# GAT edge pass: attention scores accumulated in PSUM and copied to SBUF once per chunk, the weight columns moved to another PSUM bank, and a new ScalarE/VectorE split of the row weighting

A Trainium2 kernel in raw Bass, reviewed for correctness before it was run.

## The reference

~~~python
import numpy as np
import jax
import jax.numpy as jnp
def _softmax(x, axis=-1):
    return jax.nn.softmax(x, axis=axis)
def _gelu(x):
    return jax.nn.gelu(x, approximate=True)
def _silu(x):
    return jax.nn.silu(x)
def _sigmoid(x):
    return jax.nn.sigmoid(x)
def _layernorm(x, axis=-1, eps=1e-05):
    m = jnp.mean(x, axis=axis, keepdims=True)
    v = jnp.var(x, axis=axis, keepdims=True)
    return (x - m) / jnp.sqrt(v + eps)
def _scatter_add(tgt, idx, src, axis=0):
    return tgt.at[idx].add(src)
def _segment_sum(src, seg, n):
    return jax.ops.segment_sum(src, seg, n)
kernel_name = 'mk_gnn_preln_d2_gnn_r16_51bd5f'
def setup_inputs(seed: int=0):
    np.random.seed(seed)
    _w = jnp.asarray
    def _rec_inputs():
        import jax
        import jax.numpy as jnp
        _gk = jax.random.key(seed)
        x = -0.0005121 + 1.001 * jax.random.normal(jax.random.fold_in(_gk, 1), (6250, 128), jnp.float32)
        src = jax.random.randint(jax.random.fold_in(_gk, 2), (100000,), 0, 6250, jnp.int32)
        dst = jnp.minimum((6250 * jax.random.uniform(jax.random.fold_in(_gk, 3), (100000,)) ** 2.0).astype(jnp.int32), 99999)
        _o = jnp.argsort(dst, stable=True)
        src = src[_o]
        dst = dst[_o]
        return (x, src, dst)
    x, src, dst = _rec_inputs()
    def _L0_gnn_setup():
        import jax, jax.numpy as jnp
        import numpy as np
        N = 25000
        E = 25000
        D = 128
        H = 3
        NEG_SLOPE = 0.2
        BN_EPS = 1e-05
        def _gatv2(x, edge_index, Wl, bl, Wr, br, att, bias):
            n = x.shape[0]
            h, d = att.shape
            loops = jnp.arange(n)
            src = jnp.concatenate([edge_index[0], loops])
            dst = jnp.concatenate([edge_index[1], loops])
            xl = (x @ Wl + bl).reshape(n, h, d)
            xr = (x @ Wr + br).reshape(n, h, d)
            e = jax.nn.leaky_relu(xl[src] + xr[dst], NEG_SLOPE)
            score = jnp.einsum('ehd,hd->eh', e, att)
            m = jax.ops.segment_max(score, dst, num_segments=n)
            ex = jnp.exp(score - m[dst])
            denom = jax.ops.segment_sum(ex, dst, num_segments=n)
            alpha = ex / denom[dst]
            out = jax.ops.segment_sum(alpha[:, :, None] * xl[src], dst, num_segments=n)
            return out.reshape(n, h * d) + bias
        def _batchnorm(x, gamma, beta):
            mu = jnp.mean(x, axis=0)
            var = jnp.var(x, axis=0)
            return gamma * (x - mu) * jax.lax.rsqrt(var + BN_EPS) + beta
        key = jax.random.key(seed)
        ks = iter(jax.random.split(key, 32))
        s = 0.1
        p = {}
        p['x'] = jax.random.normal(next(ks), (N, D), jnp.float32)
        p['edge_index'] = jax.random.randint(next(ks), (2, E), 0, N, jnp.int64)
        for i in (1, 2):
            p[f'Wl{i}'] = s * jax.random.normal(next(ks), (D, H * D), jnp.float32)
            p[f'bl{i}'] = jnp.zeros((H * D,), jnp.float32)
            p[f'Wr{i}'] = s * jax.random.normal(next(ks), (D, H * D), jnp.float32)
            p[f'br{i}'] = jnp.zeros((H * D,), jnp.float32)
            p[f'att{i}'] = s * jax.random.normal(next(ks), (H, D), jnp.float32)
            p[f'bc{i}'] = jnp.zeros((H * D,), jnp.float32)
            p[f'g{i}'] = jnp.ones((D,), jnp.float32)
            p[f'be{i}'] = jnp.zeros((D,), jnp.float32)
        p['W1'] = s * jax.random.normal(next(ks), (H * D, D), jnp.float32)
        p['b1'] = jnp.zeros((D,), jnp.float32)
        p['W2'] = s * jax.random.normal(next(ks), (2 * H * D, D), jnp.float32)
        p['b2'] = jnp.zeros((D,), jnp.float32)
        return p
    _L0_gnn_all = _L0_gnn_setup()
    _L0_gnn_in = {k: v for k, v in _L0_gnn_all.items() if k in ('Wl1', 'bl1', 'Wr1', 'br1', 'att1', 'bc1', 'g1', 'be1', 'Wl2', 'bl2', 'Wr2', 'br2', 'att2', 'bc2', 'g2', 'be2', 'W1', 'b1', 'W2', 'b2')}
    del _L0_gnn_all
    def _L1_gnn_setup():
        import jax, jax.numpy as jnp
        import numpy as np
        N_NODES = 3125
        N_EDGES = 50000
        D_MODEL = 128
        N_HEAD = 8
        key = jax.random.key(seed)
        k1, k2, k3, k4, k5 = jax.random.split(key, 5)
        scale = 1.0 / np.sqrt(D_MODEL)
        return {'embeds': jax.random.normal(k1, (N_NODES, D_MODEL), dtype=jnp.float32), 'edge_index': jax.random.randint(k2, (2, N_EDGES), 0, N_NODES, dtype=jnp.int64), 'qTrans': jax.random.normal(k3, (D_MODEL, D_MODEL), dtype=jnp.float32) * scale, 'kTrans': jax.random.normal(k4, (D_MODEL, D_MODEL), dtype=jnp.float32) * scale, 'vTrans': jax.random.normal(k5, (D_MODEL, D_MODEL), dtype=jnp.float32) * scale, 'ln_scale': jnp.ones((D_MODEL,), dtype=jnp.float32), 'ln_bias': jnp.zeros((D_MODEL,), dtype=jnp.float32)}
    _L1_gnn_all = _L1_gnn_setup()
    _L1_gnn_in = {k: v for k, v in _L1_gnn_all.items() if k in ('qTrans', 'kTrans', 'vTrans', 'ln_scale', 'ln_bias')}
    del _L1_gnn_all
    return {'x': x, 'src': src, 'dst': dst, 'L0_gnn_Wl1': _L0_gnn_in['Wl1'], 'L0_gnn_bl1': _L0_gnn_in['bl1'], 'L0_gnn_Wr1': _L0_gnn_in['Wr1'], 'L0_gnn_br1': _L0_gnn_in['br1'], 'L0_gnn_att1': _L0_gnn_in['att1'], 'L0_gnn_bc1': _L0_gnn_in['bc1'], 'L0_gnn_g1': _L0_gnn_in['g1'], 'L0_gnn_be1': _L0_gnn_in['be1'], 'L0_gnn_Wl2': _L0_gnn_in['Wl2'], 'L0_gnn_bl2': _L0_gnn_in['bl2'], 'L0_gnn_Wr2': _L0_gnn_in['Wr2'], 'L0_gnn_br2': _L0_gnn_in['br2'], 'L0_gnn_att2': _L0_gnn_in['att2'], 'L0_gnn_bc2': _L0_gnn_in['bc2'], 'L0_gnn_g2': _L0_gnn_in['g2'], 'L0_gnn_be2': _L0_gnn_in['be2'], 'L0_gnn_W1': _L0_gnn_in['W1'], 'L0_gnn_b1': _L0_gnn_in['b1'], 'L0_gnn_W2': _L0_gnn_in['W2'], 'L0_gnn_b2': _L0_gnn_in['b2'], 'L1_gnn_qTrans': _L1_gnn_in['qTrans'], 'L1_gnn_kTrans': _L1_gnn_in['kTrans'], 'L1_gnn_vTrans': _L1_gnn_in['vTrans'], 'L1_gnn_ln_scale': _L1_gnn_in['ln_scale'], 'L1_gnn_ln_bias': _L1_gnn_in['ln_bias']}
def reference(x, src, dst, L0_gnn_Wl1, L0_gnn_bl1, L0_gnn_Wr1, L0_gnn_br1, L0_gnn_att1, L0_gnn_bc1, L0_gnn_g1, L0_gnn_be1, L0_gnn_Wl2, L0_gnn_bl2, L0_gnn_Wr2, L0_gnn_br2, L0_gnn_att2, L0_gnn_bc2, L0_gnn_g2, L0_gnn_be2, L0_gnn_W1, L0_gnn_b1, L0_gnn_W2, L0_gnn_b2, L1_gnn_qTrans, L1_gnn_kTrans, L1_gnn_vTrans, L1_gnn_ln_scale, L1_gnn_ln_bias):
    import jax
    import jax.numpy as jnp
    def _L0_gnn_ref(x, edge_index, Wl1, bl1, Wr1, br1, att1, bc1, g1, be1, Wl2, bl2, Wr2, br2, att2, bc2, g2, be2, W1, b1, W2, b2):
        import jax, jax.numpy as jnp
        import numpy as np
        N = 25000
        E = 25000
        D = 128
        H = 3
        NEG_SLOPE = 0.2
        BN_EPS = 1e-05
        def _gatv2(x, edge_index, Wl, bl, Wr, br, att, bias):
            n = x.shape[0]
            h, d = att.shape
            loops = jnp.arange(n)
            src = jnp.concatenate([edge_index[0], loops])
            dst = jnp.concatenate([edge_index[1], loops])
            xl = (x @ Wl + bl).reshape(n, h, d)
            xr = (x @ Wr + br).reshape(n, h, d)
            e = jax.nn.leaky_relu(xl[src] + xr[dst], NEG_SLOPE)
            score = jnp.einsum('ehd,hd->eh', e, att)
            m = jax.ops.segment_max(score, dst, num_segments=n)
            ex = jnp.exp(score - m[dst])
            denom = jax.ops.segment_sum(ex, dst, num_segments=n)
            alpha = ex / denom[dst]
            out = jax.ops.segment_sum(alpha[:, :, None] * xl[src], dst, num_segments=n)
            return out.reshape(n, h * d) + bias
        def _batchnorm(x, gamma, beta):
            mu = jnp.mean(x, axis=0)
            var = jnp.var(x, axis=0)
            return gamma * (x - mu) * jax.lax.rsqrt(var + BN_EPS) + beta
        x_in = _gatv2(x, edge_index, Wl1, bl1, Wr1, br1, att1, bc1)
        h = _batchnorm(x_in @ W1 + b1, g1, be1)
        h = jax.nn.relu(h)
        h2 = _gatv2(h, edge_index, Wl2, bl2, Wr2, br2, att2, bc2)
        out = jnp.concatenate([h2, x_in], axis=1) @ W2 + b2
        out = _batchnorm(out, g2, be2)
        return jax.nn.relu(out)
    def _L1_gnn_ref(embeds, edge_index, qTrans, kTrans, vTrans, ln_scale, ln_bias):
        import jax, jax.numpy as jnp
        import numpy as np
        N_NODES = 3125
        N_EDGES = 50000
        D_MODEL = 128
        N_HEAD = 8
        rows = edge_index[0]
        cols = edge_index[1]
        n, d = embeds.shape
        e = rows.shape[0]
        h = N_HEAD
        hd = d // h
        rowEmbeds = embeds[rows]
        colEmbeds = embeds[cols]
        q = (rowEmbeds @ qTrans).reshape(e, h, hd)
        k = (colEmbeds @ kTrans).reshape(e, h, hd)
        v = (colEmbeds @ vTrans).reshape(e, h, hd)
        att = jnp.einsum('ehd,ehd->eh', q, k)
        att = jnp.clip(att, -10.0, 10.0)
        expAtt = jnp.exp(att)
        attNorm = jax.ops.segment_sum(expAtt, rows, num_segments=n)[rows]
        att = expAtt / (attNorm + 1e-08)
        resEdges = (att[:, :, None] * v).reshape(e, d)
        res = jax.ops.segment_sum(resEdges, rows, num_segments=n)
        res = res + embeds
        mu = jnp.mean(res, axis=-1, keepdims=True)
        var = jnp.var(res, axis=-1, keepdims=True)
        out = (res - mu) * jax.lax.rsqrt(var + 1e-06) * ln_scale + ln_bias
        return out
    edge_index = jnp.stack([src, dst])
    h = jnp.maximum(_layernorm(x, axis=-1), 0.0)
    x = x + _L0_gnn_ref(h, edge_index, L0_gnn_Wl1, L0_gnn_bl1, L0_gnn_Wr1, L0_gnn_br1, L0_gnn_att1, L0_gnn_bc1, L0_gnn_g1, L0_gnn_be1, L0_gnn_Wl2, L0_gnn_bl2, L0_gnn_Wr2, L0_gnn_br2, L0_gnn_att2, L0_gnn_bc2, L0_gnn_g2, L0_gnn_be2, L0_gnn_W1, L0_gnn_b1, L0_gnn_W2, L0_gnn_b2)
    h = jnp.maximum(_layernorm(x, axis=-1), 0.0)
    x = x + _L1_gnn_ref(h, edge_index, L1_gnn_qTrans, L1_gnn_kTrans, L1_gnn_vTrans, L1_gnn_ln_scale, L1_gnn_ln_bias)
    return x
_drawn_inputs = setup_inputs
def setup_inputs(seed=0):
    import zlib
    import numpy as np
    out = dict(_drawn_inputs(seed))
    spreads = {'L0_gnn_bl1': (0.0, 0.39),
     'L0_gnn_br1': (0.0, 0.342),
     'L0_gnn_bc1': (0.0, 0.8),
     'L0_gnn_g1': (1.0, 0.2),
     'L0_gnn_be1': (0.0, 0.1),
     'L0_gnn_bl2': (0.0, 0.581),
     'L0_gnn_br2': (0.0, 0.531),
     'L0_gnn_bc2': (0.0, 0.8),
     'L0_gnn_g2': (1.0, 0.2),
     'L0_gnn_be2': (0.0, 0.1),
     'L0_gnn_b1': (0.0, 0.8),
     'L0_gnn_b2': (0.0, 0.8),
     'L1_gnn_ln_scale': (1.0, 0.2),
     'L1_gnn_ln_bias': (0.0, 0.1)}
    factors = {}
    for name, (base, spread) in spreads.items():
        noise = np.random.default_rng([zlib.crc32(name.encode()), seed]).standard_normal(out[name].shape)
        drawn = base * np.exp(spread * noise) if base else spread * noise
        out[name] = jnp.asarray(drawn.astype(out[name].dtype))
    for name, factor in factors.items():
        out[name] = (out[name] * factor).astype(out[name].dtype)
    return out
~~~

## The kernel before

This version passed the check below.

Parts that the change does not touch are left out, as marked.

~~~python
from contextlib import ExitStack
import concourse.bass as bass
from concourse import mybir
F32 = mybir.dt.float32
BF16 = mybir.dt.bfloat16
F16 = mybir.dt.float16
I32 = mybir.dt.int32
ALU = mybir.AluOpType
ACT = mybir.ActivationFunctionType
AX_X = mybir.AxisListType.X
PE, DVE = mybir.EngineType.PE, mybir.EngineType.DVE
ds = bass.ds
P = 128
N, D = 6250, 128
E = 100000
H = 3
HD = H * D
DW = D + 2
HE = H * DW
NB = -(-N // P)
NPAD = NB * P
TAIL = N - (NB - 1) * P
EC = 125
COLS = E // EC
CU = 8
RROWS = COLS // CU
DEEP = 16
MOVE = 8
PAD_KEY = 16384
SLOTROW = 1024
TG = SLOTROW // P
TILES = P * TG
SLOTS = TILES * P
G = 4
GS = 2
GROUPS = -(-((E + N + NB * (GS * P - 1)) // (GS * P)) // 16) * 16
T_DST = GROUPS * GS
CT = 16
CG = CT // GS
CROW = CT + 1
CR = H * CROW
SPARE = NB * HE
MIDDLE = T_DST * P // 2
T_SRC = -(-((E + NB * (P - 1)) // P) // (2 * G)) * 2 * G
assert max(T_DST, T_SRC) <= TILES and GROUPS <= 512
BLOCK_BITS = 6
assert NB <= 1 << BLOCK_BITS and G * BLOCK_BITS <= 24 and TILES % G == 0
LH = 8
KV = 2 * D
VW = D + LH
BIG = 3.0e38
SLOPE = 0.2
NODE_W = max((NB + 1) * HE, 2 * NPAD + NB * VW)
WORK_W = 14200
# ... lines 55 to 99 left out
class Core:
    def __init__(self, nc, ctx):
        self.nc, self.ctx = nc, ctx
        def sb(name, shape, dt):
            return ctx.enter_context(nc.sbuf_tensor(name, shape, dt))
# ... lines 105 to 128 left out
        self.psum = ctx.enter_context(nc.psum_tensor("bank", [P, 8 * 512], F32))
        self.bank = [self.psum[:, i * 512:(i + 1) * 512] for i in range(8)]
        def dram(name, shape, dt):
            return nc.dram_tensor(name, shape, dt, kind="Internal").ap()
# ... lines 133 to 143 left out
    def sem(self, name):
        s = self.nc.alloc_semaphore(name)
        self.passing.append(s)
        return s
    def gather_sem(self, name):
        return self.ctx.enter_context(self.nc.semaphore(name))
    def recycle(self):
# ... lines 151 to 155 left out
        for s in self.passing:
            self.nc.release_semaphore(s)
# ... lines 158 to 195 left out
def sort_by_dst(k, io, beside):
    nc = k.nc
    cut = Carver(k.node)
    HALF = CU // 2
# ... lines 200 to 207 left out
    CLASSES = 2 * HALF
# ... lines 209 to 216 left out
    W = HALF * NB
# ... lines 218 to 235 left out
    with nc.Block() as block:
# ... lines 237 to 244 left out
        def _(dve):
# ... lines 246 to 253 left out
            for n, name in enumerate(("dst", "src")):
                for half in range(2):
                    dve.wait_ge(turned, 2 * n + half + 1)
                    dst = key[name].rearrange("p (r g) -> p g r", g=CU)[:, 4 * half:4 * half + 4, :]
                    do(nc.vector.tensor_copy(dst, k.bank[2 * n + half][0:EC, 0:4 * RROWS].rearrange("p (g r) -> p g r", g=4)))
# ... lines 259 to 267 left out
        def _(pe):
            for n, name in enumerate(("dst", "src")):
                pe.wait_ge(rows_ready, n + 1)
                for half in range(2):
                    for g in range(4):
                        c = (4 * half + g) * EC
                        last = nc.tensor.transpose(k.bank[2 * n + half][0:EC, g * RROWS:(g + 1) * RROWS],
                                                   rows[name][:, c:c + EC], k.ident[0:RROWS, 0:RROWS])
                    last.then_inc(turned, 1)
    oh_ready = [k.sem(f"h_ready{s}") for s in range(2)]
    oh_free, blank = [k.sem(f"h_free{s}") for s in range(2)], k.sem("h_blank")
    counts = k.bank[0][:, 0:2 * W]
    halves = COLS // HALF
    HU = 8
# ... lines 282 to 313 left out
    with nc.Block() as block:
        @block.vector
        def _(dve):
# ... lines 317 to 324 left out
            do(nc.vector.memset(middle_row, float(MIDDLE)))
            dve.wait_ge(summed, 1)
            block_tiles(k, do, k.bank[1][:, 0:NB], tot_i, tiles_f, tend, tbase, blk_f, blk_i, junk, GS)
            nc.vector.tensor_copy(blk_i, blk_f).then_inc(blk_ready, 1)
# ... lines 329 to 341 left out
        def _(pe):
            pe.wait_ge(cnt_ready, 1)
            nc.tensor.matmul(k.bank[1][:, 0:NB], k.ones[:, :], cnt, start=True, stop=True)
            nc.tensor.matmul(k.bank[2][:, 0:NB], k.upper[:, :], cnt, start=True, stop=True).then_inc(summed, 1)
        @block.sync
        def _(sp):
# ... lines 348 to 364 left out
    R = CU
    with nc.Block() as block:
# ... lines 367 to 383 left out
        def _(act):
            def round_table(j, s):
# ... lines 386 to 388 left out
                else:
                    act.wait_ge(inited, s + 1)
                nc.scalar.copy(coarse[s % 2], run[s % 2]).then_inc(coarse_set, 1)
            def keep_rows(j, s):
                h = R * j + s
                act.wait_ge(matched, h + 1)
                if later(h, 2):
                    act.wait_ge(looked, h - 1)
                nc.scalar.copy(oh_lo[s % 2].rearrange("p u m -> p (u m)"), flip[s % 2]).then_inc(lo_set, 1)
            def mark_earlier(j, s):
                h = R * j + s
# ... lines 400 to 539 left out
class SortBySrc:
# ... lines 541 to 575 left out
    def count(self, act):
        for b in range(NB):
            if b >= 2:
                act.wait_ge(self.counted, b - 1)
            self.one_hot(act, b, b, self.oh[b % 2], accum_out=self.lane[:, b:b + 1]).then_inc(self.counted, 1)
    def on_scalar(self, act, read, steps):
        act.wait_ge(read, steps)
# ... lines 583 to 589 left out
    def on_vector(self, dve):
        k, nc, rank = self.k, self.k.nc, self.rank
        do = Order(dve, self.order)
        dve.wait_ge(self.summed, 1)
        block_tiles(k, do, k.bank[2][:, 0:NB], self.tot_i, self.tiles_f, self.tend, self.tbase, self.blk_f, self.blk_i,
                    self.junk)
# ... lines 596 to 610 left out
    def on_tensor(self, pe):
# ... lines 612 to 614 left out
        nc.tensor.matmul(k.bank[2][0:EC, NB:2 * NB], k.upper[0:EC, 0:EC], self.lane, start=True,
                         stop=True).then_inc(self.summed, 1)
        for b in range(NB):
            pe.wait_ge(self.term_ready, b + 1)
# ... lines 619 to 627 left out
    def permute(self):
# ... lines 629 to 639 left out
        def on_vector(dve):
# ... lines 641 to 683 left out
            for n, row in enumerate(rows):
                t = min(P, T_SRC - n * P)
                dve.wait_ge(turned, n // 4 + 1)
                nc.vector.tensor_copy(row[0:t, :], k.bank[4 + n // 4][0:t, n % 4 * P:(n % 4 + 1) * P]).then_inc(rows_set, 1)
        def on_tensor(pe):
# ... lines 689 to 704 left out
            for n in range(len(rows)):
# ... lines 706 to 708 left out
                if n % 4 == 3 or n == len(rows) - 1:
                    last.then_inc(turned, 1)
        def on_scalar(act):
            def scale(j, s, c):
# ... lines 713 to 729 left out
def slot_tables(k, rec, block_dram, gathered, key, tag):
# ... lines 731 to 748 left out
    with nc.Block() as block:
# ... lines 750 to 766 left out
        def _(dve):
# ... lines 768 to 813 left out
            for n, col in enumerate((k.gather_col, k.lo_col)):
                for half, (g0, g1) in enumerate(((0, 4), (4, TG))):
                    dve.wait_ge(turned, 2 * n + half + 1)
                    out = col[:, :].rearrange("p (t g) -> p g t", g=TG)[:, g0:g1, :]
                    ps = k.bank[2 * n + half][:, 0:(g1 - g0) * P].rearrange("p (g t) -> p g t", t=P)
                    do(nc.vector.tensor_copy(out, ps))
        @block.tensor
        def _(pe):
            pe.wait_ge(rows_ready, 1)
            for n, rows in enumerate((node_f, lo_f)):
                for half, (g0, g1) in enumerate(((0, 4), (4, TG))):
                    for g in range(g0, g1):
                        last = nc.tensor.transpose(k.bank[2 * n + half][:, (g - g0) * P:(g - g0 + 1) * P],
                                                   rows[:, g * P:(g + 1) * P], k.ident[:, :])
                    last.then_inc(turned, 1)
            pe.wait_ge(stay_set, 1)
            nc.tensor.matmul(k.bank[4][:, 0:GROUPS], k.ones[0:1, :], stay, start=True, stop=True).then_inc(spread, 1)
# ... lines 831 to 861 left out
def norm_parts(k, work, x, rows, scratch, load, tag):
# ... lines 863 to 875 left out
    def on_scalar(act):
# ... lines 877 to 881 left out
        def relu(j, s):
            if reused(j):
                act.wait_ge(turned[s], j)
            nc.scalar.activation(stage[s], rows[:, ds((2 * j + s) * P, P)], ACT.Relu).then_inc(staged[s], 1)
        pipeline(act, NB, [(0, relu)])
    def on_tensor(pe):
        def turn(j, s):
            pe.wait_ge(staged[s], j + 1)
            if reused(j):
                pe.wait_ge(kept[s], j)
            nc.tensor.transpose(k.bank[s][:, 0:P], stage[s], k.ident[:, :]).then_inc(turned[s], 1)
        pipeline(pe, NB, [(0, turn)])
    def on_vector(dve):
# ... lines 895 to 900 left out
        def keep(j, s):
            dve.wait_ge(turned[s], j + 1)
            nc.vector.tensor_copy(k.hT[:, ds((2 * j + s) * P, P)], k.bank[s][:, 0:P]).then_inc(kept[s], 1)
        pipeline(dve, NB, [(0, keep)])
# ... lines 905 to 911 left out
def table_parts(k, gathered_w, local_ws, gather_w, local_w, table, local, bias_rows, att, tag, relu=None):
# ... lines 913 to 955 left out
    def on_scalar(act):
        def take(j, s):
# ... lines 958 to 960 left out
            if relu is None:
                nc.scalar.copy(stage[s], rows).then_inc(staged[s], 1)
            else:
                nc.scalar.activation(stage[s], rows, ACT.Relu, bias=relu[1], scale=relu[0]).then_inc(staged[s], 1)
        def copy(j, s):
            act.wait_ge(done[s], j + 1)
            if reused(j):
                act.wait_ge(stored[s], 16 * j)
            nc.scalar.copy(out[s], k.bank[s][:, 0:gather_w]).then_inc(copied[s], 1)
        pipeline(act, NB, [(1, take), (0, copy)])
    def on_vector(dve):
# ... lines 972 to 983 left out
        def keep(j, s):
            dve.wait_ge(done[s], j + 1)
            to = local[:, ds((2 * j + s) * local_w, local_w)]
            if bias_rows:
                nc.vector.tensor_tensor(to, k.bank[2 + s][:, 0:local_w], bias[0], ALU.add).then_inc(kept[s], 1)
            else:
                nc.vector.tensor_copy(to, k.bank[2 + s][:, 0:local_w]).then_inc(kept[s], 1)
        pipeline(dve, NB, [(0, keep)])
    return on_sync, on_scalar, on_tensor, on_vector
def node_tables(k, *parts):
    on_sync, on_scalar, on_tensor, on_vector = table_parts(k, *parts)
    with k.nc.Block() as block:
        block.sync(on_sync)
        block.scalar(on_scalar)
        block.tensor(on_tensor)
        block.vector(on_vector)
def gat_edges(k, att, tag):
    nc = k.nc
    groups, U = GROUPS, 2 * CG
    V = 4
    W = GS * HE
    cut = Carver(k.wide)
    ring = cut(U * W)
    ring4 = ring.rearrange("p (t h w) -> p t h w", h=H, w=DW)
    z = [cut(W) for _ in range(V)]
    pick = [cut(2 * GS * P) for _ in range(2)]
    place = [cut(GS * P) for _ in range(2)]
    lo_bc = [cut(GS * P, BF16) for _ in range(2)]
    index = [cut(CT, I32) for _ in range(2)]
    att_w = cut(HE)
    score = [cut(CR) for _ in range(2)]
    gate = [cut(4 * P, F32, CR) for _ in range(2)]
    rowgate = [cut(2 * CR, F32, 1) for _ in range(2)]
    fwd, bwd, local, peak, shift, ex = (cut(P, F32, CR) for _ in range(6))
    ends, cfwd, cbwd = cut(CR + 1, F32, 1), cut(CR + 1, F32, 1), cut(CR + 1, F32, 1)
    drop, fade = cut(H, F32, 1), cut(H, F32, 1)
    first = [cut(1) for _ in range(2)]
    fade_col = [cut(H) for _ in range(2)]
    pair = [k.psum[:, s * 1024:(s + 1) * 1024].rearrange("p (u c) -> p u c", u=GS) for s in range(2)]
    sums_in = [k.bank[4 + s][:, 0:HE] for s in range(2)]
    rows_in = k.bank[6][0:CR, 0:P]
    ends_in = [k.bank[6][0:1, 128 + 64 * d:128 + 64 * d + CR] for d in range(2)]
    init_in = [k.bank[6][0:CR, 256 + d:257 + d] for d in range(2)]
    cols_in = k.bank[7][:, 0:CR]
    fade_in = k.bank[7][:, 64:64 + H]
    by_chunk = lambda v: v.rearrange("o (h t) -> o h t", t=CROW)
    gathered = [k.gather_sem(f"a{tag}_gathered{s}") for s in range(U)]
    index_set, lo_ready, gate_set = ([k.sem(f"a{tag}_{n}{s}") for s in range(2)] for n in ("index", "lo", "gate"))
    names = ("loaded", "order", "preset", "picked", "looked", "added", "weighed", "reduced", "placed", "weighted",
             "byvec", "summed", "acced", "fixed")
    (loaded, order, preset, picked, looked, added, weighed, reduced, placed, weighted, byvec, summed, acced,
     fixed) = (k.sem(f"a{tag}_{n}") for n in names)
    names = ("turned", "scanned", "endsT", "seq", "carried", "carryT", "m1", "dropped", "m2", "shifted", "exped", "back",
             "weights", "faded", "lane", "dimmed")
    (turned, scanned, endsT, seq_set, carried, carryT, m1_set, dropped, m2_set, shifted, exped, back, weights, faded,
     lane_set, dimmed) = (k.sem(f"a{tag}_{n}") for n in names)
    def chunk(j, s):
        return 2 * j + s // CG
    with nc.Block() as block:
        @block.gpsimd
        def _(pool):
            def gather(j, s):
                g = U * j + s
                pool.wait_ge(index_set[s // CG], 16 * j + 16)
                if reused(j):
                    pool.wait_ge(summed, g - U + 1)
                pool.nop(nofuse=True)
                for u in range(GS):
                    at = s * W + u * HE
                    n = s % CG * GS + u
                    pool.indirect_dma_start(ring[:, at:at + HE], None, k.xl,
                                            bass.IndirectOffsetOnAxis(ap=index[s // CG][:, n:n + 1], axis=0)
                                            ).then_inc(gathered[s], 16)
            pipeline(pool, groups, [(0, gather)], U)
        @block.sync
        def _(sp):
            sp.dma_start(by_head(att_w)[:, :, 0:D], att.rearrange("h d -> (h d)").partition_broadcast(P)
                         .rearrange("p (h d) -> p h d", h=H)).then_inc(loaded, 16)
            sp.wait_ge(preset, 1)
            def load_index(j, s):
                if s % CG:
                    return
                if reused(j):
                    for n in range(s, s + CG):
                        sp.wait_ge(gathered[n], 16 * GS * j)
                        sp.nop(nofuse=True)
                sp.dma_start(index[s // CG], k.gather_col[:, ds(chunk(j, s) * CT, CT)]).then_inc(index_set[s // CG], 16)
            def load_keys(j, s):
# ... lines 1072 to 1074 left out
                if later(g, 4):
                    sp.wait_ge(picked, CG * j + s // 2 - 1)
                    sp.nop(nofuse=True)
                sp.dma_start(lo_bc[s // 2 % 2], k.lo_slot[ds(g * (GS * P), 2 * GS * P)].partition_broadcast(P)
                             ).then_inc(lo_ready[s // 2 % 2], 16)
            def load_gates(j, s):
                if s % CG:
                    return
                n = s // CG
                if reused(j):
                    sp.wait_ge(shifted, chunk(j, s) - 1)
                    sp.nop(nofuse=True)
                for h in range(H):
                    sp.dma_start(gate[n][h * CROW:h * CROW + CT, :], k.gates[ds(chunk(j, s) * CT, CT), :]
                                 ).then_inc(gate_set[n], 16)
                    for d in range(2):
                        at = d * CR + h * CROW + 1 - d
                        sp.dma_start(rowgate[n][0:1, at:at + CT], k.rowgates[d:d + 1, ds(chunk(j, s) * CT, CT)]
                                     ).then_inc(gate_set[n], 16)
            pipeline(sp, groups, [(12, load_index), (8, load_keys), (0, load_gates)], U)
        @block.tensor
        def _(pe):
            def look(j, s):
                g = U * j + s
                if s % 2 == 0:
                    pe.wait_ge(picked, CG * j + s // 2 + 1)
                if later(g, 2):
                    pe.wait_ge(added, g - 1)
                columns = k.nc.values_load_multi_w_load_instructions(
                    k.from_col[0:1, ds(g, 1)], engines=(PE,), min_val=0, max_val=(NB - 1) * HE,
                    skip_runtime_bounds_check_because="every block was limited to NB - 1 before it was multiplied")[1]
                for u in range(GS):
                    c = (s % 2 * GS + u) * P
                    last = nc.tensor.matmul(pair[s % 2][:, u, 0:HE], pick[s // 2 % 2][:, c:c + P],
                                            k.node[:, ds(columns[0], HE)], start=True, stop=True)
                last.then_inc(looked, 1)
            def sums(j, s):
                g = U * j + s
                pe.wait_ge(placed, g + 1)
                pe.wait_ge(weighted, g + 1)
                pe.wait_ge(byvec, CG * j + s // 2 + 1)
                if later(g, 2):
                    pe.wait_ge(acced, g - 1)
                for u in range(GS):
                    at = s * W + u * HE
                    last = nc.tensor.matmul(sums_in[s % 2], place[s % 2][:, u * P:(u + 1) * P], ring[:, at:at + HE],
                                            start=u == 0, stop=u == GS - 1)
                last.then_inc(summed, 1)
            def turn(j, s):
                if s % CG != CG - 1:
                    return
                c = chunk(j, s)
                pe.wait_ge(reduced, U * j + s + 1)
                if later(c):
                    pe.wait_ge(shifted, c)
                pe.nop(nofuse=True)
                nc.tensor.transpose(rows_in, score[s // CG], k.ident[:, :]).then_inc(turned, 1)
            def turn_ends(j, s):
                if s % CG != CG - 1:
                    return
                pe.wait_ge(scanned, chunk(j, s) + 1)
                pe.nop(nofuse=True)
                nc.tensor.transpose(ends_in[0], fwd[:, P - 1:P], k.ident[0:CR, 0:CR])
                nc.tensor.transpose(ends_in[1], bwd[:, 0:1], k.ident[0:CR, 0:CR]).then_inc(endsT, 1)
            def turn_carry(j, s):
                if s % CG != CG - 1:
                    return
                pe.wait_ge(carried, chunk(j, s) + 1)
                pe.nop(nofuse=True)
                nc.tensor.transpose(init_in[0], cfwd[:, 0:CR], k.ident[0:1, 0:1])
                nc.tensor.transpose(init_in[1], cbwd[:, 1:CR + 1], k.ident[0:1, 0:1]).then_inc(carryT, 1)
            def turn_back(j, s):
                if s % CG != CG - 1:
                    return
                c = chunk(j, s)
                pe.wait_ge(exped, c + 1)
                if later(c):
                    pe.wait_ge(weights, c)
                pe.nop(nofuse=True)
                nc.tensor.transpose(cols_in, ex, k.ident[0:CR, 0:CR])
                nc.tensor.matmul(fade_in, k.ones[0:1, :], fade, start=True, stop=True).then_inc(back, 1)
            pipeline(pe, groups, [(-2, turn), (2, look), (-2, turn_ends), (-12, sums), (-2, turn_carry), (-3, turn_back)], U)
        @block.scalar
        def _(act):
            def exps(j, s):
                if s % CG != CG - 1:
                    return
                c = chunk(j, s)
                act.wait_ge(shifted, c + 1)
                act.wait_ge(dropped, c + 1)
                if later(c):
                    act.wait_ge(back, c)
                nc.scalar.activation(ex, shift, ACT.Exp)
                nc.scalar.activation(fade, drop, ACT.Exp).then_inc(exped, 1)
            def weight(j, s):
                act.wait_ge(weights, chunk(j, s) + 1)
                for u in range(GS):
                    for h in range(H - 1 if s % 2 == 0 else H):
                        row = ring4[:, s * GS + u, h, :]
                        last = nc.scalar.activation(row[:, 0:D], row[:, 0:D], ACT.Copy, scale=row[:, D:D + 1])
                last.then_inc(weighted, 1)
            def reduce(j, s):
                g = U * j + s
                c = chunk(j, s)
                act.wait_ge(weighed, g + 1)
                if s % CG == 0:
                    if later(c, 2):
                        act.wait_ge(turned, c - 1)
                    else:
                        act.wait_ge(preset, 1)
                for u in range(GS):
                    for h in range(H):
                        at = z[s % V][:, u * HE + h * DW:u * HE + (h + 1) * DW]
                        to = h * CROW + s % CG * GS + u
                        last = nc.scalar.activation(at, at, ACT.Copy, accum_out=score[s // CG][:, to:to + 1])
                last.then_inc(reduced, 1)
            pipeline(act, groups, [(-3, exps), (-11, weight), (0, reduce)], U)
        @block.vector
        def _(dve):
            do = Order(dve, order)
            spare = k.node[:, SPARE:SPARE + HE]
            do(nc.vector.memset(spare, 0.0))
            for n in range(2):
                do(nc.vector.memset(score[n], 0.0))
                do(nc.vector.memset(gate[n], 0.0))
                do(nc.vector.memset(rowgate[n], -BIG))
            do(nc.vector.memset(ends, 0.0))
            do(nc.vector.memset(cfwd, -BIG))
            nc.vector.memset(cbwd, 0.0).then_inc(preset, 1)
            dve.wait_ge(preset, 1)
            dve.wait_ge(loaded, 16)
            do(nc.vector.tensor_scalar(by_head(att_w)[:, :, 0:D], by_head(att_w)[:, :, 0:D], 1.0 - SLOPE, None, ALU.mult))
            do(nc.vector.memset(by_head(att_w)[:, :, D:D + 1], SLOPE))
            do(nc.vector.memset(by_head(att_w)[:, :, D + 1:D + 2], -SLOPE))
            def picks(j, s):
                if s % 2:
                    return
                g = U * j + s
                dve.wait_ge(lo_ready[s // 2 % 2], 16 * (4 * j + s // 4) + 16)
                if later(g, 4):
                    dve.wait_ge(looked, g - 2)
                nc.vector.tensor_scalar(pick[s // 2 % 2], lo_bc[s // 2 % 2], k.part_f[:, 0:1], None, ALU.is_equal
                                        ).then_inc(picked, 1)
            def first_lane(j, s):
                if s % CG:
                    return
                dve.wait_ge(picked, CG * j + s // 2 + 1)
                nc.vector.tensor_copy(first[s // CG], pick[s // 2 % 2][:, 0:1]).then_inc(lane_set, 1)
            def add(j, s):
                g = U * j + s
                dve.wait_ge(gathered[s], 16 * GS * j + 16 * GS)
                dve.wait_ge(looked, g + 1)
                if later(g, V):
                    dve.wait_ge(reduced, g - V + 1)
                nc.vector.tensor_tensor(z[s % V].rearrange("p (u e) -> p u e", u=GS), pair[s % 2][:, :, 0:HE],
                                        ring[:, s * W:(s + 1) * W].rearrange("p (u e) -> p u e", u=GS), ALU.add
                                        ).then_inc(added, 1)
            def weigh(j, s):
                g = U * j + s
                dve.wait_ge(added, g + 1)
                zu = z[s % V].rearrange("p (u e) -> p u e", u=GS)
                nc.vector.scalar_tensor_tensor(out=zu, in0=zu, scalar=0.0, in1=att_w.unsqueeze(1).to_broadcast([P, GS, HE]),
                                               op0=ALU.max, op1=ALU.mult).then_inc(weighed, 1)
            def places(j, s):
                g = U * j + s
                if later(g, 2):
                    dve.wait_ge(summed, g - 1)
                key_rows(k, place[s % 2], k.lo_col, g * GS, GS).then_inc(placed, 1)
            def weight(j, s):
                if s % 2:
                    return
                dve.wait_ge(weights, chunk(j, s) + 1)
                rows = ring4[:, s * GS:(s + 1) * GS, H - 1, :]
                nc.vector.tensor_tensor(rows[:, :, 0:D], rows[:, :, 0:D], rows[:, :, D:D + 1].to_broadcast([P, GS, D]),
                                        ALU.mult).then_inc(byvec, 1)
            into = []
            def add_up(j, s):
                g = U * j + s
                at_start = not later(g)
                if s % 4 == 3 or at_start:
                    n = 3 if at_start else 4 if not isinstance(g, int) or g + 4 <= groups else groups - g
                    into[:] = [None] * at_start + list(k.nc.values_load_multi_w_load_instructions(
                        k.into_col[0:1, ds(g, n)], engines=(DVE,), min_val=0, max_val=SPARE,
                        skip_runtime_bounds_check_because="a column of a block or of the spare block")[1])
                to = into[(s - 3) % 4]
                dve.wait_ge(summed, g + 1)
                if later(g):
                    dve.wait_ge(acced, g)
                if s % CG == 0:
                    dve.wait_ge(faded, chunk(j, s) + 1)
                    for h in range(H):
                        last = nc.vector.scalar_tensor_tensor(
                            out=k.node[:, h * DW:][:, ds(to, DW)], in0=spare[:, h * DW:(h + 1) * DW],
                            scalar=fade_col[s // CG][:, h:h + 1], in1=sums_in[s % 2][:, h * DW:(h + 1) * DW],
                            op0=ALU.mult, op1=ALU.add)
                else:
                    last = nc.vector.scalar_tensor_tensor(
                        out=k.node[:, ds(to, HE)], in0=spare, scalar=k.stays[:, ds(g, 1)], in1=sums_in[s % 2],
                        op0=ALU.mult, op1=ALU.add)
                last.then_inc(acced, 1)
            def scans(j, s):
                if s % CG != CG - 1:
                    return
                n = s // CG
                dve.wait_ge(turned, chunk(j, s) + 1)
                dve.wait_ge(gate_set[n], 16 * 9 * j + 16 * 9)
                nc.vector.tensor_tensor_scan(fwd, gate[n][:, 0:P], rows_in, -BIG, ALU.add, ALU.max)
                nc.vector.tensor_tensor_scan(bwd[:, ::-1], gate[n][:, 2 * P:3 * P][:, ::-1], rows_in[:, ::-1], -BIG, ALU.add,
                                             ALU.max).then_inc(scanned, 1)
            def sequence(j, s):
# ... lines 1285 to 1288 left out
                nc.vector.tensor_tensor(local, fwd, bwd, ALU.max)
                nc.vector.tensor_copy(by_chunk(ends[:, 0:CR])[:, :, 0:1], by_chunk(cfwd[:, 0:CR])[:, :, CT:CT + 1])
                dve.wait_ge(endsT, c + 1)
                nc.vector.tensor_copy(by_chunk(ends[:, 1:CR + 1])[:, :, 0:CT], by_chunk(ends_in[0])[:, :, 0:CT]
                                      ).then_inc(seq_set, 1)
            def carry(j, s):
# ... lines 1295 to 1301 left out
            def spread_fwd(j, s):
# ... lines 1303 to 1306 left out
                nc.vector.scalar_tensor_tensor(out=drop, in0=by_chunk(ends[:, 0:CR])[:, :, 0], scalar=gate[n][0:1, 0:1],
                                               in1=by_chunk(cbwd[:, 0:CR])[:, :, 0], op0=ALU.subtract, op1=ALU.subtract
                                               ).then_inc(fixed, 1)
                dve.wait_ge(carryT, c + 1)
                nc.vector.scalar_tensor_tensor(out=peak, in0=gate[n][:, P:2 * P], scalar=init_in[0], in1=local,
                                               op0=ALU.add, op1=ALU.max).then_inc(m1_set, 1)
            def spread_bwd(j, s):
                if s % CG != CG - 1:
                    return
                n, c = s // CG, chunk(j, s)
                dve.wait_ge(fixed, c + 1)
                nc.vector.tensor_scalar(drop, drop, 0.0, None, ALU.min).then_inc(dropped, 1)
                dve.wait_ge(m1_set, c + 1)
# ... lines 1320 to 1329 left out
            def spread_weights(j, s):
# ... lines 1331 to 1334 left out
                rows = ring4[:, n * CT:(n + 1) * CT, :, D]
                nc.vector.tensor_copy(rows, cols_in.rearrange("p (h t) -> p t h", t=CROW)[:, 0:CT, :]).then_inc(weights, 1)
                dve.wait_ge(lane_set, c + 1)
                nc.vector.tensor_scalar(fade_col[n], fade_in, -1.0, first[n], ALU.add, ALU.mult).then_inc(dimmed, 1)
                dve.wait_ge(dimmed, c + 1)
                nc.vector.tensor_scalar(fade_col[n], fade_col[n], 1.0, k.stays[:, ds(chunk(j, s) * CG, 1)], ALU.add, ALU.mult
                                        ).then_inc(faded, 1)
# ... lines 1342 to 1348 left out
def node_layer(k, row_biases, mats, outs, tag):
    nc = k.nc
    cut = Carver(k.work)
    M = len(mats)
# ... lines 1353 to 1363 left out
    with nc.Block() as block:
# ... lines 1365 to 1373 left out
        def _(pe):
            pe.wait_ge(loaded, 16 * n_loads)
            def turn(j, s):
# ... lines 1377 to 1379 left out
                for h in range(H):
                    last = nc.tensor.transpose(k.bank[s][:, h * P:(h + 1) * P], rows[s][:, h * P:(h + 1) * P], k.ident[:, :])
                last.then_inc(turned[s], 1)
            def products(j, s):
                pe.wait_ge(copied[s], j + 1)
# ... lines 1385 to 1393 left out
        def _(act):
            def copy(j, s):
                act.wait_ge(turned[s], j + 1)
                if reused(j):
                    act.wait_ge(done[s], j)
                nc.scalar.copy(turned_rows[s], k.bank[s][:, 0:HD]).then_inc(copied[s], 1)
            pipeline(act, NB, [(0, copy)])
        @block.vector
        def _(dve):
# ... lines 1403 to 1408 left out
            def biased(j, s):
                if reused(j):
                    dve.wait_ge(turned[s], j)
                b = 2 * j + s
                for h in range(H):
# ... lines 1414 to 1431 left out
def batch_norm(k, y, gamma, beta, scale, shift, tag, early=None):
    nc = k.nc
    cut = Carver(k.work[:, 0:400])
    CH = 250
# ... lines 1436 to 1479 left out
def residual_tables(k, io, scale, shift, x_loaded, h, q_area):
# ... lines 1481 to 1494 left out
    with nc.Block() as block:
# ... lines 1496 to 1506 left out
        def _(act):
            for b in range(NB):
                if b >= 4:
                    act.wait_ge(turned, b - 3)
                nc.scalar.activation(stage[b % 4], k.y2[:, at(b)], ACT.Relu, bias=shift, scale=scale).then_inc(staged, 1)
            act.wait_ge(var_set, 1)
            nc.scalar.activation(rstd, rstd, ACT.Sqrt).then_inc(rooted, 1)
            act.wait_ge(shifted, 1)
            for t in range(NB + 3):
# ... lines 1516 to 1519 left out
                if b >= 0:
                    act.wait_ge(done, b + 1)
                    if b >= 4:
                        act.wait_ge(stored[b % 4], 16 * (b // 4))
                    nc.scalar.copy(out[b % 4], k.bank[2 + b % 3][:, 0:KV]).then_inc(copied, 1)
        @block.tensor
        def _(pe):
            for b in range(NB):
                pe.wait_ge(staged, b + 1)
                if b >= 4:
                    pe.wait_ge(kept, b - 3)
                nc.tensor.transpose(k.bank[b % 4][:, 0:P], stage[b % 4], k.ident[:, :]).then_inc(turned, 1)
            pe.wait_ge(weights, 48)
            for t in range(NB + 2):
# ... lines 1534 to 1548 left out
        def _(dve):
            do = Order(dve, order)
            dve.wait_ge(x_loaded, 32)
            for t in range(NB + 2):
                if t < NB:
                    dve.wait_ge(turned, t + 1)
                    nc.vector.tensor_tensor(k.y2[:, at(t)], k.bank[t % 4][:, 0:P], k.hT[:, at(t)], ALU.add).then_inc(kept, 1)
                if 0 <= t - 1 < NB:
# ... lines 1557 to 1581 left out
def edge_attention(k, q_area, acc):
    nc = k.nc
    groups = T_SRC // G
    U, B = 8, 8
# ... lines 1586 to 1603 left out
    with nc.Block() as block:
# ... lines 1605 to 1629 left out
        def _(pe):
# ... lines 1631 to 1641 left out
            def sums(j, s):
# ... lines 1643 to 1646 left out
                for u in range(G):
                    last = nc.tensor.matmul(total[s % 2][u], place[s % 2][:, u * P:(u + 1) * P],
                                            wv[s % 2][:, u * VW:(u + 1) * VW], start=True, stop=True)
                last.then_inc(summed, 1)
            pipeline(pe, groups, [(5, look), (1, sums)], U)
        @block.scalar
        def _(act):
            def weights(j, s):
                g = U * j + s
                act.wait_ge(clipped, g + 1)
                if later(g, 2):
                    act.wait_ge(summed, g - 1)
                nc.scalar.activation(w4[s % 2][:, :, D:VW], att[s % 2].rearrange("p (u h) -> p u h", u=G),
                                     ACT.Exp).then_inc(exped, 1)
# ... lines 1661 to 1673 left out
        def _(dve):
# ... lines 1675 to 1700 left out
            def places(j, s, g):
                if later(g, 2):
                    dve.wait_ge(summed, g - 1)
                key_rows(k, place[s % 2], k.lo_src, snapped(dve, g * G), G)
            def weigh(j, s, g):
# ... lines 1706 to 1711 left out
            def find_columns(j, s, g):
                if s % 4 == 0:
                    columns[:] = tile_columns(k, DVE, acc_col, g * G, 4 * G, VW)
                dve.wait_ge(summed, g + 1)
            def add(u):
                def fn(j, s, g):
                    if u > 0 or later(g):
                        dve.wait_ge(added, g * G + u)
                    to = acc[:, ds(columns[s % 4 * G + u], VW)]
                    nc.vector.tensor_tensor(to, to, total[s % 2][u], ALU.add).then_inc(added, 1)
                return fn
            pipeline(dve, groups, [(3, multiply), (0, find_columns), (0, add(0)), (3, reduce), (0, add(1)),
                                   (2, places), (0, add(2)), (3, clip), (0, add(3)), (2, weigh)], U, True)
def finish(k, io, acc, h, x, scratch):
    nc = k.nc
    cut = Carver(k.work)
    CB = 7
# ... lines 1729 to 1789 left out
def program(nc, io):
    with ExitStack() as ctx:
        k = Core(nc, ctx)
        g = {n: io[f"L0_gnn_{n}"] for n in ("bl1", "bc1", "g1", "be1", "bl2", "bc2", "g2", "be2", "W1", "b1", "W2", "b2")}
        scale = ctx.enter_context(nc.sbuf_tensor("bn_scale", [P, 1], F32))
        shift = ctx.enter_context(nc.sbuf_tensor("bn_shift", [P, 1], F32))
# ... lines 1796 to 1812 left out
_INS = ["x", "src", "dst"] + [f"L0_gnn_{n}" for n in (
    "Wl1", "bl1", "Wr1", "br1", "att1", "bc1", "g1", "be1", "Wl2", "bl2", "Wr2", "br2", "att2", "bc2", "g2", "be2",
    "W1", "b1", "W2", "b2")] + [f"L1_gnn_{n}" for n in ("qTrans", "kTrans", "vTrans", "ln_scale", "ln_bias")]
def kernel(**inputs):
# ... lines 1817 to 1821 left out
    for name in _INS:
        a = np.ascontiguousarray(inputs[name])
        arrays[f"in_{name}"] = a
        io[name] = nc.dram_tensor(f"in_{name}", a.shape, mybir.dt.from_np(a.dtype), kind="ExternalInput").ap()
    io["out"] = nc.dram_tensor("out_0", (N, D), F32, kind="ExternalOutput").ap()
# ... lines 1827 to 1830 left out
~~~

## The change

ScalarE now drops each per-tile score sum into a PSUM column, which it reaches faster than SBUF, and copies the finished chunk of scores to SBUF once for the TensorE transpose. Bank 7 is given over to these sums, so the transposed weights and the fade row move to free columns of bank 6, and the next chunk's transpose waits until VectorE has read them. VectorE also gives up half of its share of the row weighting: it scales one head in one group out of four instead of one out of two, and ScalarE scales the rest.

~~~diff
--- before.py
+++ after.py
@@ -1023,17 +1023,18 @@
     sums_in = [k.bank[4 + s][:, 0:HE] for s in range(2)]
     rows_in = k.bank[6][0:CR, 0:P]
     ends_in = [k.bank[6][0:1, 128 + 64 * d:128 + 64 * d + CR] for d in range(2)]
     init_in = [k.bank[6][0:CR, 256 + d:257 + d] for d in range(2)]
-    cols_in = k.bank[7][:, 0:CR]
-    fade_in = k.bank[7][:, 64:64 + H]
+    score_in = [k.bank[7][:, 128 + 64 * n:128 + 64 * n + CR] for n in range(2)]
+    cols_in = k.bank[6][:, 384:384 + CR]
+    fade_in = k.bank[6][:, 448:448 + H]
     by_chunk = lambda v: v.rearrange("o (h t) -> o h t", t=CROW)
     gathered = [k.gather_sem(f"a{tag}_gathered{s}") for s in range(U)]
     index_set, lo_ready, gate_set = ([k.sem(f"a{tag}_{n}{s}") for s in range(2)] for n in ("index", "lo", "gate"))
     names = ("loaded", "order", "preset", "picked", "looked", "added", "weighed", "reduced", "placed", "weighted",
-             "byvec", "summed", "acced", "fixed")
+             "byvec", "summed", "acced", "fixed", "scored")
     (loaded, order, preset, picked, looked, added, weighed, reduced, placed, weighted, byvec, summed, acced,
-     fixed) = (k.sem(f"a{tag}_{n}") for n in names)
+     fixed, scored) = (k.sem(f"a{tag}_{n}") for n in names)
     names = ("turned", "scanned", "endsT", "seq", "carried", "carryT", "m1", "dropped", "m2", "shifted", "exped", "back",
              "weights", "faded", "lane", "dimmed")
     (turned, scanned, endsT, seq_set, carried, carryT, m1_set, dropped, m2_set, shifted, exped, back, weights, faded,
      lane_set, dimmed) = (k.sem(f"a{tag}_{n}") for n in names)
@@ -1111,9 +1112,9 @@
             def sums(j, s):
                 g = U * j + s
                 pe.wait_ge(placed, g + 1)
                 pe.wait_ge(weighted, g + 1)
-                pe.wait_ge(byvec, CG * j + s // 2 + 1)
+                pe.wait_ge(byvec, CG // 2 * j + s // 4 + 1)
                 if later(g, 2):
                     pe.wait_ge(acced, g - 1)
                 for u in range(GS):
                     at = s * W + u * HE
@@ -1123,11 +1124,13 @@
             def turn(j, s):
                 if s % CG != CG - 1:
                     return
                 c = chunk(j, s)
-                pe.wait_ge(reduced, U * j + s + 1)
+                pe.wait_ge(scored, c + 1)
                 if later(c):
                     pe.wait_ge(shifted, c)
+                    pe.nop(nofuse=True)
+                    pe.wait_ge(dimmed, c)
                 pe.nop(nofuse=True)
                 nc.tensor.transpose(rows_in, score[s // CG], k.ident[:, :]).then_inc(turned, 1)
             def turn_ends(j, s):
                 if s % CG != CG - 1:
@@ -1168,9 +1171,9 @@
                 nc.scalar.activation(fade, drop, ACT.Exp).then_inc(exped, 1)
             def weight(j, s):
                 act.wait_ge(weights, chunk(j, s) + 1)
                 for u in range(GS):
-                    for h in range(H - 1 if s % 2 == 0 else H):
+                    for h in range(H - 1 if s % 4 == 0 else H):
                         row = ring4[:, s * GS + u, h, :]
                         last = nc.scalar.activation(row[:, 0:D], row[:, 0:D], ACT.Copy, scale=row[:, D:D + 1])
                 last.then_inc(weighted, 1)
             def reduce(j, s):
@@ -1178,25 +1181,30 @@
                 c = chunk(j, s)
                 act.wait_ge(weighed, g + 1)
                 if s % CG == 0:
                     if later(c, 2):
-                        act.wait_ge(turned, c - 1)
+                        act.wait_ge(scored, c - 1)
                     else:
                         act.wait_ge(preset, 1)
                 for u in range(GS):
                     for h in range(H):
                         at = z[s % V][:, u * HE + h * DW:u * HE + (h + 1) * DW]
                         to = h * CROW + s % CG * GS + u
-                        last = nc.scalar.activation(at, at, ACT.Copy, accum_out=score[s // CG][:, to:to + 1])
+                        last = nc.scalar.activation(at, at, ACT.Copy, accum_out=score_in[s // CG][:, to:to + 1])
                 last.then_inc(reduced, 1)
+                if s % CG == CG - 1:
+                    act.wait_ge(reduced, g + 1)
+                    if later(c, 2):
+                        act.wait_ge(turned, c - 1)
+                    nc.scalar.copy(score[s // CG], score_in[s // CG]).then_inc(scored, 1)
             pipeline(act, groups, [(-3, exps), (-11, weight), (0, reduce)], U)
         @block.vector
         def _(dve):
             do = Order(dve, order)
             spare = k.node[:, SPARE:SPARE + HE]
             do(nc.vector.memset(spare, 0.0))
             for n in range(2):
-                do(nc.vector.memset(score[n], 0.0))
+                do(nc.vector.memset(score_in[n], 0.0))
                 do(nc.vector.memset(gate[n], 0.0))
                 do(nc.vector.memset(rowgate[n], -BIG))
             do(nc.vector.memset(ends, 0.0))
             do(nc.vector.memset(cfwd, -BIG))
@@ -1240,9 +1248,9 @@
                 if later(g, 2):
                     dve.wait_ge(summed, g - 1)
                 key_rows(k, place[s % 2], k.lo_col, g * GS, GS).then_inc(placed, 1)
             def weight(j, s):
-                if s % 2:
+                if s % 4:
                     return
                 dve.wait_ge(weights, chunk(j, s) + 1)
                 rows = ring4[:, s * GS:(s + 1) * GS, H - 1, :]
                 nc.vector.tensor_tensor(rows[:, :, 0:D], rows[:, :, 0:D], rows[:, :, D:D + 1].to_broadcast([P, GS, D]),
~~~

## The check

The check is the build for the chip, then a run in the instruction-level simulator with its race detector on. The run must end, and the outputs must be finite and agree with the reference within bounds. The ways it can end:

A. it passes
B. a data race: two accesses to the same memory (SBUF, PSUM or DRAM) that nothing orders, a PSUM bank conflict among them
C. a semaphore race: a wait that different increments can meet, or an increment or clear that is not ordered with a wait and can change what the wait sees
D. deadlock or hang: instructions wait on each other for ever, whether the build finds the cycle, the simulator stops, or the run times out
E. NaN or inf turns up in an output or on the way
F. wrong values: finite, but they differ from the reference by more than the check allows
G. a read of memory that was never written or still holds another tile's data, or an access out of bounds
H. the build refuses the kernel: no space, an operand or instruction that the hardware rules do not allow, or a check of the builder such as low-precision accumulation
I. the chip stops the program with an error

## The review, before the run

Constants: GS=2, CT=16, CG=8, U=16, CROW=17, CR=51. GROUPS works out to 464, which is 29 full trips of 16, so there is no partial trip.

**Bank 6, now shared by five TensorE outputs (the riskiest part).** The columns are disjoint: rows 0–127, ends 128–178 and 192–242, init 256–257, weights 384–434, fade 448–450. The Trainium skill (PSUM — Partial Sum Buffer) says two engines in one bank and quadrant collide even at different columns, so every TensorE write must be ordered against every VectorE read.
- `turn(c)` waits `shifted >= c` and the new `dimmed >= c`. Together these cover chunk c-1's reads of rows, ends and init, then `cols_in` (earlier in VectorE order), then `fade_in`, which the `dimmed` instruction itself reads.
- `turn_ends` waits `scanned` and `turn_carry` waits `carried`, both as before.
- `turn_back(c)` newly writes bank 6. It waits `exped`, which follows `shifted` and `dropped`, so the init reads are over. VectorE's next bank 6 read is `cols_in`, and the weights it produces depend on `back`.
- All of these are single start/stop products or transposes. No accumulation group is open in the bank, so cleared written-bits cost nothing.

**Does the `dimmed` wait deadlock?** `turn(c)` runs at TensorE step 8c+9. `turn_back(c-1)` runs at 8c+2. `sums` of group 8c-6 at step 8c+6 already needs `acced` of group 8c-8, which needs `faded(c-1)`, and that comes after `dimmed(c-1)`. The wait is therefore already met when TensorE reaches it. `dimmed` cannot overshoot either, since `dimmed(c)` needs `turn_back(c)`.

**Bank 7.** `score_in` occupies columns 128–178 and 192–242. VectorE clears both before `preset`, and ScalarE waits `preset` for chunks 0 and 1. After that only ScalarE touches the bank, so no two engines meet there. The clear also supplies the 17th column of each head, which no sum writes.

**Score hand-over.**
- The copy waits `act.wait_ge(reduced, g + 1)`, ScalarE's own semaphore, so the last sum has landed. Earlier sums rest on in-order completion, as TensorE's old `reduced` wait did.
- `score[n]` is rewritten only after `turned >= c - 1`, so chunk c-2 has been transposed.
- `score_in[n]` is rewritten only after `scored >= c - 1`, so chunk c-2 has been copied.
- `turn` waits `scored >= c + 1`, one increment per chunk, two per trip.
- The SBUF `score` lost its memset, but the copy writes all 51 columns on 128 partitions, so nothing unwritten is read.
- ScalarE waits for `turned(c-2)` at step 8c+7. TensorE issues that at 8c-7, so there is no cycle.

**Weighting split.** VectorE runs at s=0,4,8,12, giving four `byvec` increments per trip. The wait `CG // 2 * j + s // 4 + 1` gives 4j+1 for s=0–3 and 4j+4 for s=12–15, which matches. ScalarE skips head 2 exactly when `s % 4 == 0`, so each row is scaled once. `sums` still waits `weighted` for every group, so ring reuse behind `summed` still holds.

**Operands and numerics.** The sums are fp32, one word per partition, and the Trainium skill (PSUM — Partial Sum Buffer) lets ScalarE write 4-byte dtypes there. `accum_out` overwrote its column before, since columns were already reused across chunks without clearing, and PSUM does not change that. The fp32 copy adds no rounding that matters. One more semaphore is allocated and is named uniquely per tag.

**Least trusted place.** The accumulator output into PSUM comes first, since no visible code elsewhere does it and a builder check might object. Second are the hidden lines of `spread_bwd`, which must not read bank 6 after `shifted`. `shifted` already guarded the next chunk's overwrite of bank 6.

Chances: A 86%, B 5%, C 1%, D 2%, E 1%, F 1%, G 1%, H 3%, I 0%.

Forecast: A

## The result

The version passed the check. It also gave the right result on a Trainium2 chip.

## An earlier try

An earlier version of this change failed with a data race:

~~~text
PsumBankConflict: PSUM bank conflict (core 0): PE WRITE(bank) and the earlier Activation WRITE(bank) both use PSUM bank 7, partitions 0-31, and nothing orders them: the earlier instruction is Activation instruction #2614 and engine PE is only synchronized with Activation instructions through #2608. Two engines may not access one 2048-byte PSUM bank within the same 32-partition quadrant at the same time, reads included and whether or not their bytes overlap (here partitions 0-127 on Activation and 0-127 on PE): the bank is one single-ported RAM per partition and the hardware does not arbitrate. On trn2 the NEFF runs to completion and NRT reports TRAINIUM_NC_ERROR_TYPE_PSUM_COLLISION (NRT_EXEC_COMPLETED_WITH_ERR, code 1004), a colliding read can return corrupted data and a colliding Activation or DVE write is mostly dropped; measured for every pairing of a PE write, an Activation read or write and a DVE read or write in one block, clean across quadrants and across banks. Order the two with a semaphore wait, or put them on different banks. (neuron-cc's scheduler fences such pairs, in a pass concourse does not run; Tile serializes the accesses to each PSUM bank.)
[cut]
~~~

From that version to this one:

~~~diff
--- before.py
+++ after.py
@@ -1019,20 +1019,20 @@
     drop, fade = cut(H, F32, 1), cut(H, F32, 1)
     first = [cut(1) for _ in range(2)]
     fade_col = [cut(H) for _ in range(2)]
     pair = [k.psum[:, s * 1024:(s + 1) * 1024].rearrange("p (u c) -> p u c", u=GS) for s in range(2)]
     sums_in = [k.bank[4 + s][:, 0:HE] for s in range(2)]
     rows_in = k.bank[6][0:CR, 0:P]
     ends_in = [k.bank[6][0:1, 128 + 64 * d:128 + 64 * d + CR] for d in range(2)]
     init_in = [k.bank[6][0:CR, 256 + d:257 + d] for d in range(2)]
     score_in = [k.bank[7][:, 128 + 64 * n:128 + 64 * n + CR] for n in range(2)]
-    cols_in = k.bank[7][:, 0:CR]
-    fade_in = k.bank[7][:, 64:64 + H]
+    cols_in = k.bank[6][:, 384:384 + CR]
+    fade_in = k.bank[6][:, 448:448 + H]
     by_chunk = lambda v: v.rearrange("o (h t) -> o h t", t=CROW)
     gathered = [k.gather_sem(f"a{tag}_gathered{s}") for s in range(U)]
     index_set, lo_ready, gate_set = ([k.sem(f"a{tag}_{n}{s}") for s in range(2)] for n in ("index", "lo", "gate"))
     names = ("loaded", "order", "preset", "picked", "looked", "added", "weighed", "reduced", "placed", "weighted",
              "byvec", "summed", "acced", "fixed", "scored")
     (loaded, order, preset, picked, looked, added, weighed, reduced, placed, weighted, byvec, summed, acced,
      fixed, scored) = (k.sem(f"a{tag}_{n}") for n in names)
     names = ("turned", "scanned", "endsT", "seq", "carried", "carryT", "m1", "dropped", "m2", "shifted", "exped", "back",
              "weights", "faded", "lane", "dimmed")
@@ -1122,18 +1122,20 @@
                                             start=u == 0, stop=u == GS - 1)
                 last.then_inc(summed, 1)
             def turn(j, s):
                 if s % CG != CG - 1:
                     return
                 c = chunk(j, s)
                 pe.wait_ge(scored, c + 1)
                 if later(c):
                     pe.wait_ge(shifted, c)
+                    pe.nop(nofuse=True)
+                    pe.wait_ge(dimmed, c)
                 pe.nop(nofuse=True)
                 nc.tensor.transpose(rows_in, score[s // CG], k.ident[:, :]).then_inc(turned, 1)
             def turn_ends(j, s):
                 if s % CG != CG - 1:
                     return
                 pe.wait_ge(scanned, chunk(j, s) + 1)
                 pe.nop(nofuse=True)
                 nc.tensor.transpose(ends_in[0], fwd[:, P - 1:P], k.ident[0:CR, 0:CR])
                 nc.tensor.transpose(ends_in[1], bwd[:, 0:1], k.ident[0:CR, 0:CR]).then_inc(endsT, 1)
~~~

## Which parts matter

Each of these was run through the same check:

- the change without its part at lines 1127 to 1130 (from `pe.wait_ge(reduced, U * j + s + 1)`) of the kernel before: failed with a data race ("RaceCondition: Single-core race (core 0) / READ(feat_area) without proper synchronization with prior op WRITE(feat_area) which is Activation instruction #2594, but this READ is only synchronized with Activation instructions through #2593. / Prior Instruction I-10918 : ACT TensorCopy wait:S[a1_reduced]>=8 out=[dt.float32@feat_area_set+24342:[[26744, 128], [1, 51]]] in=[dt.float32@bank_set+3712:[[4096, 128], [1, 51]]]  update:S[a1_scored]++1")
- the change without its part at lines 1189 to 1191 (from `last = nc.scalar.activation(at, at, ACT.Copy, accum_out=score[s // CG]`) of the kernel before: deadlocked ("DeadlockException: Deadlock detected! / simulate(): machine quiescent with 17 timeline(s) still parked — deadlock: /   core 0 I-10940: parked on DeviceAcquire { device: Engine { engine: Activation, component: WAIT_STAGE }, role: OTHER, parts: DeviceParts { mask: 65535, mode: 0 } }")

## Why

The version holds because each buffer that moved kept one ordered chain of writers and readers. Three failing runs show what two of those chains rest on.

**Bank 7.** In the earlier try, `cols_in` and `fade_in` stayed in bank 7 beside `score_in`. The check reported "PE WRITE(bank) and the earlier Activation WRITE(bank) both use PSUM bank 7". The columns were disjoint, but the message says byte overlap does not matter. `turn_back` can write one chunk's weights while ScalarE's `reduce` drops sums for a later group, and no wait of TensorE covers those sums. Now the two TensorE outputs sit at `k.bank[6][:, 384:384 + CR]` and `k.bank[6][:, 448:448 + H]`. Bank 7 is touched by VectorE's memsets before `preset` and by ScalarE afterwards.

**Bank 6.** TensorE writes five areas and VectorE reads them.
- `turn_back` follows `exped`, hence `shifted` and `dropped`, so the reads of the earlier areas are over.
- `turn` waits `shifted` and `pe.wait_ge(dimmed, c)`, and the `dimmed` instruction is the reader of `fade_in`.

By count, that second wait is already implied. `sums` of group 8c-6 waits `acced >= 8c-7`. That is `add_up` of group 8c-8, which waits `faded`, and `faded` follows `dimmed`. Under the offsets as the review reads them, this `sums` precedes `turn(c)` on TensorE. Leaving out only the `dimmed` wait was not run.

**Hand-over through SBUF.** ScalarE copies after `act.wait_ge(reduced, g + 1)`, and TensorE transposes after `pe.wait_ge(scored, c + 1)`. The run that kept the old wait on `reduced` failed. The copy, shown with `wait:S[a1_reduced]>=8`, and the transpose were then released by the same count, so the transpose could read `score` while the copy wrote it. The message puts TensorE one ScalarE instruction short: #2593 against #2594. That run also lacked the `dimmed` wait, but the race printed is on `score`.

**The increment itself.** The run without the copy, which also kept the sums going straight into SBUF `score`, deadlocked. In code order on TensorE, `turn` of chunk 0 waits for `scored >= 1`. The increments of `scored` come from the copy at the end of `reduce` for s=7 and s=15, which that run lacks. VectorE's `scans` of chunk 0 waits `turned` from that transpose, so ScalarE then stops in `reduce`, which waits `weighed`. The message names only an instruction parked on Activation's WAIT_STAGE; the rest of this chain is read from the code.

**ScalarE reading its own sums.** The Trainium skill (VectorE: DVE Perf Modes) records a ScalarE accumulator output read stale as the next op's `scale` operand when no semaphore stands between them. Here the copy reads its sums as a tensor input, and `act.wait_ge(reduced, g + 1)` puts a semaphore before that read. Its removal alone was not run.

**Counts of the split.** VectorE gives four `byvec` increments per trip, and `CG // 2 * j + s // 4 + 1` asks for 4j+1 to 4j+4. The old formula would have asked for eight by s=14 of the first trip, while only four belong to that trip. Keeping `s % 2` in ScalarE's head range would have left head H-1 unscaled in groups with `s % 4 == 2`. Neither slip was run.

**Initial values.** The memset moved to `score_in`, so the 17th column of each head is written before the copy reads it. The correct result also fits `accum_out` overwriting its PSUM column, since the columns are reused without a clear.

The evidence does not settle whether the `dimmed` wait is needed. The hidden parts of `pipeline` and `spread_bwd` are covered only by the pass and the chip run.

## On a chip

The reported chip run gave the right result, so the accumulator output into PSUM works there for this kernel and these inputs. A simulator pass alone leaves open whether the simulator models that output as the silicon does; no page or run shown measures accumulator writes into PSUM by themselves. The bank separation rests on the code and on the tool message about bank conflicts, which says the hardware does not arbitrate.

## The review in hindsight

The forecast was right. The deciding step was to treat bank 6 and bank 7 as whole banks: "every TensorE write must be ordered against every VectorE read", and "After that only ScalarE touches the bank, so no two engines meet there". The earlier try failed on exactly the layout that this rules out. The review also followed `scored` from the copy to `turn`, and the run with the old wait shows that this link is necessary.

One loose point remains. The review lists `dimmed` as a guard of `turn` and, in the next paragraph, shows that `sums` already waits for something later on VectorE. It used that count only to exclude a deadlock and did not say that the same count, under those offsets, would make the wait redundant as an ordering.

The least-trusted place, the accumulator output into PSUM, turned out to be accepted by the build and correct on the chip.

## What to carry to other kernels

When an engine's output moves into a PSUM bank, list every other engine that touches that bank and order them bank by bank; disjoint columns do not help. When a copy is inserted between producer and consumer, move the consumer's wait to the copy's own semaphore: the old semaphore releases copy and consumer together. Check that the new semaphore's increment exists for every trip that waits on it, because without it the consumer never starts.
